# A change to a kernel

A Trainium2 kernel in raw Bass. Each change is traced through the code before it is run; then its result is given, and at the end why.

## The inputs

The reference program's inputs, by name, type and shape:

~~~text
x: float32 [12500, 128]
src: int32 [212500]
dst: int32 [212500]
edge_type_9: int32 [212500]
L0_gnn_W_msg: float32 [128, 128]
L0_gnn_b_msg: float32 [128]
L0_gnn_edge_embed: float32 [9, 128]
L0_gnn_W_ih: float32 [384, 128]
L0_gnn_W_hh: float32 [384, 128]
L0_gnn_b_ih: float32 [384]
L0_gnn_b_hh: float32 [384]
L1_gnn_eps: float32 []
L1_gnn_W1: float32 [128, 128]
L1_gnn_b1: float32 [128]
L1_gnn_gamma: float32 [128]
L1_gnn_beta: float32 [128]
L1_gnn_W2: float32 [128, 128]
L1_gnn_b2: float32 [128]
~~~

## The kernel

This version passes the check below. Parts that the changes do not touch are left out, as marked.

~~~python
from contextlib import ExitStack
import concourse.bass as bass
from concourse import mybir
N, F, E, TYPES = 12500, 128, 212500, 9
P = 128
BLOCKS = -(-N // P)
NPAD = BLOCKS * P
COLS = 1664
EPAD = COLS * P
TILES = EPAD // P
TPP = TILES // P
STEPS = E // P + BLOCKS
# ... lines 13 to 17 left out
GPC = CH // G
# ... lines 19 to 28 left out
RSLOTS = 4
BODIES = CHUNKS // RSLOTS
# ... lines 31 to 33 left out
SW = SB * P
RW = 136
PIECES, HALVES = 3, 2
TROWS = HALVES * PIECES * TYPES
KEY = F
FAR = 255.0
NBK = BLOCKS + 1
PADNODE = BLOCKS * P
LNG = 7
LNW = LNG * P
LN_TURNS = BLOCKS // LNG
NBUF = 4
NHI, NLO = 13, 8
DCOLS = 8
DPIECE = P
DPIECES = COLS // DPIECE
DROWS, DW = DCOLS * NHI, DCOLS * NLO
DIG_AT = 3
NG = 2
GW = NG * P
TURNS = BLOCKS // NG
ACT_BLOCKS = 46
VG = 4
VGROUPS = (BLOCKS - ACT_BLOCKS) // VG
FIN = 7
WIDE = 4 * P
# ... lines 60 to 67 stand in the diff
SCHUNKS = [-(-(n + BLOCKS) // CH) for n in PASSES]
FIRST_C = [sum(SCHUNKS[:z]) for z in range(NPASS)]
TILES_BY = [sum(PASSES[:z + 1]) for z in range(NPASS)]
# ... lines 71 to 78 stand in the diff
SS = -(-SUMS // P)
ROWS_D = SUMS * P
def pick_phases():
    turns = TURNS // 2
    plan, at = [(0, 1, None, 0, 0), (1, turns, None, 0, 0), (turns, turns + 1, None, 0, 0)], turns + 1
    for z in range(NPASS - 1):
        a = -(-(-(-(TILES_BY[z] + BLOCKS) // CH)) // 2)
        assert at <= a
        plan.append((at, a, None, 0, 0))
        s, n, rate = FIRST_C[z], SCHUNKS[z], SUM_RATE[z]
        plan.append((a, a + 1, s, rate, rate))
        full = n // rate
        plan.append((a + 1, a + full, s + rate, rate, rate))
        at = a + full
        if n % rate:
            plan.append((at, at + 1, s + full * rate, n % rate, rate))
            at += 1
    assert at <= PAIRS
    plan.append((at, PAIRS, None, 0, 0))
    return [p for p in plan if p[1] > p[0]]
PICK_PHASES = pick_phases()
D_OWN = NPASS * DW
D_BLK = D_OWN + NPASS * NLO
D_COL = D_BLK + NPASS * DROWS
# ... lines 103 to 107 left out
for _name, _width in (("ident", P), ("ones", P), ("before", P), ("iota", P), ("iota_p", 1), ("thr", NBK), ("node", NBK),
                      ("blk", NBK), ("step", SS), ("done", SS), ("lneps", 1), ("bneps", 1), ("pad", RW),
# ... lines 110 to 112 left out
def build_gnn(nc, x, edges, dst_next, weights, bias_cols, embed, b_msg, b2, eps1, consts, out):
    f32, i32, bf16 = mybir.dt.float32, mybir.dt.int32, mybir.dt.bfloat16
    ALU, ACT, AX = mybir.AluOpType, mybir.ActivationFunctionType, mybir.AxisListType
    ds = bass.ds
    ctx = ExitStack()
    with ctx:
# ... lines 119 to 123 left out
        def S(name):
            if name not in held:
                held[name] = ctx.enter_context(nc.semaphore(name))
            return held[name]
        def wait(engine, name, value):
            if not isinstance(value, int) or value > 0:
# ... lines 130 to 132 left out
        table_d = nc.dram_tensor("msg_table", (NPAD + 1, F), f32).ap()
# ... lines 134 to 136 left out
        sumrow_d = nc.dram_tensor("sum_block_offsets", (SS * P,), i32).ap()
        loc_d = nc.dram_tensor("step_targets", (SW, P), bf16).ap()
        rows_d = nc.dram_tensor("rows_by_src", (ROWS_D, RW), f32).ap()
        x1_d = nc.dram_tensor("x_after_layer0", (NPAD, F), f32).ap()
        H = sb("H", [P, NPAD])
        Y = sb("Y", [P, NPAD + (G - 1) * P])
# ... lines 143 to 173 left out
        lastrow = rowtab[64:65, GROUPS + TGROUPS:GROUPS + TGROUPS + 2 * NPASS * BLOCKS].rearrange("p (a b) -> p a b", a=2)
        base_s = sb("base_s", [P, NPASS, NBK])
# ... lines 176 to 185 left out
        viol = H[:, 0:COLS]
        tile_lt = viol[:, 0:NBK * TPP].rearrange("p (b t) -> p b t", t=TPP)
        blktmp = Y[:, 7 * COLS:7 * COLS + 1024].bitcast(bf16)[:, 0:SB * (BLOCKS - 1)] \
            .rearrange("p (s b) -> p s b", s=SB)
        fld = [Y[:, k * SW:(k + 1) * SW] for k in range(7)]
        fldi = [v.bitcast(i32) for v in fld]
# ... lines 192 to 196 left out
        digits = ranked[:, :, :].rearrange("p a c -> p (a c)")
# ... lines 198 to 200 left out
        skeys = [stepE[:, 2 * CH * RW + k * G * P:2 * CH * RW + (k + 1) * G * P] for k in range(2)] \
            + [digits[:, 0:G * P], blk1hf.bitcast(f32)[:, 0:G * P]]
# ... lines 203 to 225 left out
        step_at, bstep_s, part_s, boff_s = small(SS), small(SS), small(SS), small(SS, i32)
# ... lines 227 to 237 left out
        mvn = small(BLOCKS * 2)
        sdn, rstdn, nbn = small(BLOCKS), small(BLOCKS), small(BLOCKS)
        fin_mv = small(2)
        lastf = small(BLOCKS)
# ... lines 242 to 246 left out
        def bank(k):
            return ps[:, k, :]
# ... lines 249 to 281 left out
        def sum_loop(engine, body):
            with engine.Fori(0, FBODIES) as j:
                for r in range(RSLOTS):
                    body(j * RSLOTS, j, r)
            for r in range(FCH - FBODIES * RSLOTS):
                body(FBODIES * RSLOTS, FBODIES, r)
# ... lines 288 to 294 left out
        def rows_used(r):
            return 16 * len(range(r, OV, 2)) if r < 2 else 0
# ... lines 297 to 313 left out
        def _(sp):
# ... lines 315 to 318 left out
            def load_x(i):
                sp.dma_start(xbuf[i % NBUF].rearrange("p (b f) -> p b f", f=F), xv[:, i * LNG:(i + 1) * LNG, :]) \
# ... lines 321 to 331 left out
            sp.dma_start(bmsgb, b_msg.rearrange("(a f) -> a f", a=1).to_broadcast([TROWS, F])).then_inc(S("w_in"), 16)
            sp.dma_start(b2b[:, :], b2.rearrange("(a f) -> a f", a=1).to_broadcast([P, F])).then_inc(S("w_in"), 16)
# ... lines 334 to 339 left out
            sp.dma_start(table_d[NPAD:NPAD + 1, :], const("pad")[0:1, 0:F]).then_inc(S("tab_pad"), 16)
# ... lines 341 to 352 left out
            for i in range(LN_TURNS):
# ... lines 354 to 358 left out
                if i == 2:
                    sp.wait_ge(S("packed_ready"), 1)
                    sp.dma_start(fldi[1][:, 0:TILES].rearrange("p (a e) -> p a e", e=P),
# ... lines 362 to 364 left out
                sp.dma_start(table_d[0:NPAD, :].rearrange("(b p) f -> p b f", p=P)[:, i * LNG:(i + 1) * LNG, :],
                             tabt[i % NBUF].rearrange("p (b f) -> p b f", f=F)).then_inc(S(f"tab_out{i % NBUF}"), 16)
            sp.wait_ge(S("loc_ready"), 1)
            sp.dma_start(loc_d.rearrange("(s p) e -> p s e", p=P),
                         fld[1].bitcast(bf16)[:, 0:SW].rearrange("p (s e) -> p s e", e=P)).then_inc(S("loc_out"), 16)
            sp.wait_ge(S("lastrow_set"), 1)
            fixed = 0
            for z in range(NPASS):
                for c in range(USED[z] // CH, SCHUNKS[z]):
                    q = max(0, USED[z] - c * CH)
                    sp.dma_start(rows_d.rearrange("(c p k) w -> c p k w", p=P, k=CH)[FIRST_C[z] + c][:, q:CH, :],
                                 const("pad").unsqueeze(1).to_broadcast([P, CH - q, RW])).then_inc(S("pads_out"), 16)
# ... lines 377 to 386 left out
            def relay(j, r):
# ... lines 388 to 390 left out
                if not isinstance(m, int) or m >= LEAD:
# ... lines 392 to 395 left out
            padded = NPASS * BLOCKS
# ... lines 397 to 416 left out
            def cell_in(i, k):
                sp.dma_start(cell_x[k].rearrange("p (b f) -> p b f", f=F), xv[:, ds(i * NG, NG), :]) \
                    .then_inc(S(f"cell_x{k}"), 16)
            def x1_out(i):
                x1v = x1_d.rearrange("(b p) f -> p b f", p=P)
                sp.wait_ge(S("x1_kept"), i + 1)
                sp.dma_start(x1v[:, ds(i * NG, NG), :], H[:, ds(i * GW, GW)].rearrange("p (b f) -> p b f", f=F)) \
# ... lines 424 to 455 left out
            loc_in(1, 1)
            def feed(j, k, sums, first, own):
                c = j * 2 + k
                if first in FIRST_C:
                    z = FIRST_C.index(first)
                    landed(z)
                    for s, h in ((first, first % 2), (first + 1, 1 - first % 2)):
                        wait(sp, "sum_done", (s - 1) * GPC)
                        srows_in(s, h)
                if not (isinstance(c, int) and c + 2 >= CHUNKS):
                    sp.wait_ge(S("pick_oh"), (c + 1) * GPC)
                    loc_in(c + 2, k)
                for s, h in sums:
                    after = [FIRST_C[z + 1] for z in range(NPASS - 1) if isinstance(s, int) and s < FIRST_C[z + 1]]
                    if not (isinstance(s, int) and s + 2 >= after[0]):
                        sp.wait_ge(S("sum_done"), (s + 1) * GPC)
                        srows_in(s + 2, h)
            pick_loop(sp, feed)
            sp.wait_ge(S("picked"), GROUPS)
            landed(NPASS - 1)
            def rows_in(c, r):
                sp.dma_start(rrows[r].rearrange("p a w -> p (a w)"), rows_v[ds(c + OV, 1), :, :].rearrange("a p w -> (a p) w")) \
                    .then_inc(S(f"rows_in{r}"), 16)
# ... lines 479 to 487 stand in the diff
            fin_in(0)
            def next_rows(j):
                for r in range(RSLOTS):
                    sp.wait_ge(S("sum_done"), ((j - 1) * RSLOTS + r + 3) * GPC + OV * GPC)
                    rows_in(j * RSLOTS + r, r)
            with sp.Fori(1, FBODIES - 1) as j:
                next_rows(j)
                fin_in(j)
            next_rows(FBODIES - 1)
            fin_in(FBODIES - 1, BLOCKS - (FBODIES - 1) * RSLOTS * XB)
            for r in range(FCH - FBODIES * RSLOTS):
                sp.wait_ge(S("sum_done"), ((FBODIES - 1) * RSLOTS + r + 3) * GPC + OV * GPC)
                rows_in(FBODIES * RSLOTS + r, r)
            for i in range(FIN):
                sp.wait_ge(S("out_ready"), -(-((i + 1) * FINW) // WIDE))
                sp.dma_start(ov[:, i * (BLOCKS // FIN):(i + 1) * (BLOCKS // FIN), :],
                             H[:, i * FINW:(i + 1) * FINW].rearrange("p (b f) -> p b f", f=F)).then_inc(S("out_done"), 16)
            sp.wait_ge(S("out_done"), FIN * 16)
        @block.gpsimd
        def _(pool):
            pool.wait_ge(S("flag_set"), 1)
            unsorted = pool.value_load(flag[0:1, 0:1], min_val=0, max_val=1)
            with pool.If(unsorted == 0):
                pool.wait_ge(S("packed_out"), 16)
            with pool.If(unsorted != 0):
                with pool.Fori(0, COLS // G) as n:
                    pool.wait_ge(S("sort_pos"), n + 1)
                    plain(pool)
                    for q in range(G):
                        pool.indirect_dma_start(
                            out=packed_d.rearrange("a (b c) -> (a b) c", c=1),
                            out_offset=bass.IndirectOffsetOnAxis(ap=possl[:, q:q + 1], axis=0),
# ... lines 520 to 524 left out
            for s in range(SB):
                pool.indirect_dma_start(out=fldi[0][:, s * P:(s + 1) * P], out_offset=None, in_=packed_d[:, :],
                                        in_offset=bass.IndirectOffsetOnAxis(ap=tile_i[:, s:s + 1], axis=0)) \
# ... lines 528 to 539 left out
            def gather(b, h):
                pool.wait_ge(S("idx_ready"), b + 1)
                for g in range(BGROUPS):
# ... lines 543 to 546 left out
                    for q in range(G):
                        pool.indirect_dma_start(out=ring[:, r * G + q, 0:F], out_offset=None, in_=table_d[:, :],
                                                in_offset=bass.IndirectOffsetOnAxis(
                                                    ap=idxslot[:, h, g * G + q:g * G + q + 1], axis=0)) \
                            .then_inc(S(f"ring_dma{r}"), 16)
                    if g == BGROUPS // 2 and not (isinstance(b, int) and b == BATCHES - 1):
# ... lines 553 to 564 left out
            def scatter(b, h):
                pool.wait_ge(S("idx_ready"), BATCHES + b + 1)
                for g in range(BGROUPS):
# ... lines 568 to 570 left out
                    for q in range(G):
                        pool.indirect_dma_start(
                            out=rows_d[:, :], out_offset=bass.IndirectOffsetOnAxis(
                                ap=idxslot[:, h, g * G + q:g * G + q + 1], axis=0),
                            in_=ring[:, r * G + q, :], in_offset=None).then_inc(S(f"ring_dma{r}"), 16)
                    if g == BGROUPS // 2 and not (isinstance(b, int) and b == BATCHES - 1):
                        place_idx(b + 1, 1 - h, posE)
            pool.wait_ge(S("pads_out"), 16 * sum(SCHUNKS[z] - USED[z] // CH for z in range(NPASS)) + NPASS * BLOCKS * 32)
# ... lines 579 to 581 left out
            def key_onehots(c0, j, r):
                k = r % 2
                pool.wait_ge(S(f"rows_in{r}"), j * 16 + 16 + rows_used(r))
                pool.wait_ge(S("sum_done"), (c0 + r + 1 + OV) * GPC)
# ... lines 586 to 591 left out
        def _(act):
# ... lines 593 to 604 left out
            def keep_hT(i):
# ... lines 606 to 608 left out
                nc.scalar.copy(H[:, a:a + 512], bank(2 * k))
                nc.scalar.copy(H[:, a + 512:a + LNW], bank(2 * k + 1)[:, 0:LNW - 512]).then_inc(S("hT_ready"), 1)
# ... lines 611 to 636 left out
            def zero_y(a, b):
                m = (b - a) // 512 * 512
                nc.scalar.copy(Y[:, a:a + m].rearrange("p (a b) -> p a b", b=512),
                               zeros_b[:, :].unsqueeze(1).to_broadcast([P, m // 512, 512]))
# ... lines 641 to 705 left out
            def norm1(b):
                return nc.scalar.activation(H[:, ds(b * P, P)], H[:, ds(b * P, P)], ACT.Relu,
# ... lines 708 to 713 left out
            def move_rows(j, r):
# ... lines 715 to 717 left out
                nc.scalar.copy(ring[:, r * G:(r + 1) * G, KEY:KEY + 1], skeyE[:, ds(m * G, G)].unsqueeze(2))
                act.wait_ge(S("picked"), last)
                nc.scalar.copy(ring[:, r * G:(r + 1) * G, 0:F],
                               bank(r % GPC).rearrange("p (q f) -> p q f", f=F)).then_inc(S("row_moved"), 1)
# ... lines 722 to 731 left out
            def key_onehots(c0, j, r):
                k = r % 2
                act.wait_ge(S(f"rows_in{r}"), j * 16 + 16 + rows_used(r))
                act.wait_ge(S("sum_done"), (c0 + r + 1 + OV) * GPC)
# ... lines 736 to 741 left out
                for g in range(GPC):
                    act.wait_ge(S("bank_free"), (c0 + r + OV) * GPC + g + 1)
# ... lines 744 to 760 left out
        def _(dve):
            vs = nc.vector
            seq = [0]
            def link(ins):
                seq[0] += 1
                ins.then_inc(S("dve_seq"), 1)
                dve.wait_ge(S("dve_seq"), seq[0])
# ... lines 768 to 789 left out
            def digit_onehots(i):
                wait(dve, "hist_ps", i - 1)
                a = i * DPIECE
                vs.tensor_tensor(hi_oh[i % 2].rearrange("p (c h) -> p c h", h=NHI),
                                 hi_b[:, a:a + DPIECE].unsqueeze(2).to_broadcast([P, DPIECE, NHI]),
                                 iota_b[:, 0:NHI].unsqueeze(1).to_broadcast([P, DPIECE, NHI]), ALU.is_equal)
                vs.tensor_tensor(lo_oh[i % 2].rearrange("p (c h) -> p c h", h=NLO),
                                 lo_b[:, a:a + DPIECE].unsqueeze(2).to_broadcast([P, DPIECE, NLO]),
                                 iota_b[:, 0:NLO].unsqueeze(1).to_broadcast([P, DPIECE, NLO]), ALU.is_equal) \
# ... lines 799 to 802 left out
            link(vs.tensor_copy(before_b[:, :], const("before")))
# ... lines 804 to 807 left out
            vs.tensor_reduce(vcol, viol, axis=AX.X, op=ALU.add).then_inc(S("viol_summed"), 1)
            link(vs.tensor_copy(tile_end, raw_dst[:, P - 1:COLS:P]))
            dve.wait_ge(S("viol_summed"), 1)
            link(vs.tensor_tensor(tile_lt, tile_end.unsqueeze(1).to_broadcast([P, NBK, TPP]),
                                  const("node").unsqueeze(2).to_broadcast([P, NBK, TPP]), ALU.is_lt))
            vs.tensor_reduce(part_d, tile_lt, axis=AX.X, op=ALU.add).then_inc(S("tiles_counted"), 1)
# ... lines 814 to 829 left out
            with dve.If(unsorted != 0):
# ... lines 831 to 846 left out
                with dve.Fori(0, COLS // G) as n:
                    vs.tensor_tensor(sort_1h, dblk[:, ds(n * G, G)].unsqueeze(1).to_broadcast([P, NBK, G]),
                                     const("blk").unsqueeze(2).to_broadcast([P, NBK, G]), ALU.is_equal).then_inc(S("sort_oh"), 1)
# ... lines 850 to 852 left out
                    vs.tensor_reduce(possl, sort_mul.rearrange("p b q -> p q b"), axis=AX.X, op=ALU.add)
# ... lines 854 to 856 left out
            def step_blocks(first, bstep, tmp):
                link(vs.tensor_tensor(tmp, const("step")[:, 0:SB].unsqueeze(2).to_broadcast([P, SB, BLOCKS - 1]),
                                      first[:, 1:BLOCKS].unsqueeze(1).to_broadcast([P, SB, BLOCKS - 1]), ALU.is_ge))
                link(vs.tensor_reduce(bstep, tmp, axis=AX.X, op=ALU.add))
            vs.memset(bank(6)[:, 0:NPASS * DW], 0.0)
# ... lines 862 to 872 left out
            link(vs.tensor_tensor(tile_cmp, part_d[:, 1:BLOCKS].unsqueeze(1).to_broadcast([P, G, BLOCKS - 1]),
                                  tile_thr.unsqueeze(2).to_broadcast([P, G, BLOCKS - 1]), ALU.is_lt))
            link(vs.tensor_reduce(tiles_at, tile_cmp, axis=AX.X, op=ALU.add))
# ... lines 876 to 899 left out
            def digit_fields():
                dve.wait_ge(S("packed_in"), 16)
                link(vs.tensor_scalar(packed, fldi[1][:, 0:TILES], 28, None, ALU.logical_shift_right))
                link(vs.tensor_copy(hi_b, packed))
                link(vs.tensor_scalar(packed, fldi[1][:, 0:TILES], 25, NLO - 1, ALU.logical_shift_right, ALU.bitwise_and))
# ... lines 905 to 916 left out
            link(vs.tensor_tensor(digits[0:DROWS, 0:NPASS * DW].rearrange("p (z w) -> p z w", w=DW),
                                  bank(6)[0:DROWS, 0:NPASS * DW].rearrange("p (z w) -> p z w", w=DW),
                                  const("diag")[0:DROWS, :].unsqueeze(1).to_broadcast([DROWS, NPASS, DW]), ALU.mult))
            nc.vector.sem_inc(S("hist_read"), 1)
            LOC, SRC, VAL = fld[4], fld[3], fld[5]
            v3 = lambda a: a.rearrange("p (s e) -> p s e", e=P)
            dve.wait_ge(S("packed_in"), 16)
            link(vs.tensor_scalar(fldi[2][:, 0:TILES], fldi[1][:, 0:TILES], 18, None, ALU.logical_shift_right))
            vs.tensor_copy(SRC[:, 0:TILES], fldi[2][:, 0:TILES]).then_inc(S("field"), 1)
            dve.wait_ge(S("field"), 1)
            dve.wait_ge(S("step_tiles_in"), SB * 16)
            own = digits[0:DROWS, D_OWN:D_OWN + NPASS * NLO].rearrange("p (z l) -> p z l", l=NLO)
            link(vs.tensor_reduce(own, digits[0:DROWS, 0:NPASS * DW].rearrange("p (z j l) -> p z l j", l=NLO, z=NPASS),
                                  axis=AX.X, op=ALU.add))
            vs.tensor_tensor(digits[0:DROWS, D_BLK:D_BLK + NPASS * DROWS].rearrange("p (z h l) -> p z h l", l=NLO, z=NPASS),
                             own.unsqueeze(2).to_broadcast([DROWS, NPASS, NHI, NLO]),
                             const("own_hi")[0:DROWS, :].unsqueeze(1).unsqueeze(3).to_broadcast([DROWS, NPASS, NHI, NLO]),
                             ALU.mult).then_inc(S("src_digits"), 1)
            dve.wait_ge(S("fields_moved"), 4)
            dve.wait_ge(S("src_col"), 1)
            vs.tensor_copy(digits[0:DROWS, D_COL:D_COL + NPASS], bank(7)[0:DROWS, 512 - NPASS:512]).then_inc(S("src_counted"), 1)
            link(vs.tensor_scalar(fldi[1], fldi[0], 4, 16383, ALU.logical_shift_right, ALU.bitwise_and))
            link(vs.tensor_tensor(v3(LOC), v3(fldi[1]), boff_f.unsqueeze(2).to_broadcast([P, SB, P]), ALU.subtract))
            link(vs.tensor_scalar(VAL, LOC, 0.0, None, ALU.is_ge))
            link(vs.scalar_tensor_tensor(out=VAL, in0=LOC, scalar=float(P), in1=VAL, op0=ALU.is_lt, op1=ALU.mult))
            link(vs.scalar_tensor_tensor(out=LOC, in0=LOC, scalar=-FAR, in1=VAL, op0=ALU.add, op1=ALU.mult))
            link(vs.tensor_scalar(LOC, LOC, FAR, None, ALU.add))
            vs.tensor_copy(lastf[:, 3:4], LOC[:, 0:1]).then_inc(S("field"), 1)
# ... lines 945 to 954 stand in the diff
                                  const("blk").unsqueeze(1).to_broadcast([P, NPASS, NBK]), ALU.add))
            for z in range(NPASS):
                m = vs.tensor_scalar(base_s[:, z, :], firsts3[:, z, :], float(FIRST_C[z] * CH), float(P), ALU.add, ALU.mult)
            m.then_inc(S("base_s"), 1)
            link(vs.tensor_scalar(fldi[3], fldi[0], 15, None, ALU.bitwise_and))
            vs.tensor_copy(VAL, fldi[3]).then_inc(S("field"), 1)
            lastv = lastrow
            for z in range(NPASS):
                last = firsts3[64:65, z, 1:NBK]
                vs.tensor_scalar(lastv[:, 0, z * BLOCKS:(z + 1) * BLOCKS], last, float(FIRST_C[z] * CH - 1), None, ALU.add)
                link(vs.tensor_scalar(lastv[:, 1, z * BLOCKS:(z + 1) * BLOCKS], last, float(FIRST_C[z] * CH - 2), 0.0,
                                      ALU.add, ALU.max))
            dve.wait_ge(S("starts_ps_s"), 1)
            low = digits[64:65, 0:2 * NPASS * BLOCKS].bitcast(i32).rearrange("p (a b) -> p a b", a=2)
            link(vs.tensor_scalar(low, lastv, CH - 1, None, ALU.bitwise_and))
            link(vs.tensor_scalar(lastv, lastv, 4, 11, ALU.logical_shift_right, ALU.logical_shift_left))
            link(vs.tensor_tensor(lastv, lastv, low, ALU.bitwise_or))
            tmp = fldi[2][:, 0:TILES]
            vs.memset(sblkE[:, TILES:TILES + G], 0.0)
            link(vs.tensor_scalar(tmp, srcI, 7, None, ALU.logical_shift_right))
            link(vs.tensor_copy(sblkE[:, 0:TILES], tmp))
            link(vs.tensor_scalar(tmp, srcI, P - 1, None, ALU.bitwise_and))
            link(vs.tensor_copy(skeyE[:, :], tmp))
            nc.vector.sem_inc(S("fields_read"), 1)
            def step_onehots(c, k):
                wait(dve, "agg_done", (c - 1) * GPC)
                vs.tensor_tensor(type_slots(k), typE[:, ds(c * CH, CH)].unsqueeze(2).unsqueeze(3).to_broadcast([P, CH, PIECES, TYPES]),
                                 iota_ps[:, 0:TYPES].unsqueeze(1).unsqueeze(1).to_broadcast([P, CH, PIECES, TYPES]),
                                 ALU.is_equal)
                vs.tensor_tensor(oh[:, k, :, :], locE[:, ds(c * CH, CH)].unsqueeze(2).to_broadcast([P, CH, P]),
                                 iota_ps.unsqueeze(1).to_broadcast([P, CH, P]), ALU.is_equal).then_inc(S("oh_ready"), 1)
            def block_onehots(n, slot):
                wait(dve, "rank_counted", n - 3)
                vs.tensor_tensor(own_blocks(slot), sblkE[:, ds(n * G, G)].unsqueeze(2).to_broadcast([P, G, NBK]),
                                 blk_ps.unsqueeze(1).to_broadcast([P, G, NBK]), ALU.is_equal).then_inc(S("blk_made"), 1)
            def block_sums(n, slot):
                dve.wait_ge(S("blk_made"), n + 1)
                vs.tensor_reduce(blks[:, slot, :], own_blocks(slot).rearrange("p q b -> p b q"), axis=AX.X, op=ALU.add) \
# ... lines 993 to 995 left out
            def group_offsets(c, row=steprow, regs=regs):
                vs.load(regs, row[0:1, ds(c * CH, CH)].rearrange("p (g q) -> p g q", q=G)[:, :, 0])
                return [dve.snap(r, min_val=0, max_val=(BLOCKS - 1) * P) for r in regs]
            def layer0(j, k, ranks=True):
                c = j * 2 + k
                offs = group_offsets(c)
                for g in range(GPC):
                    n = c * GPC + g
                    if ranks:
                        dve.wait_ge(S("rank_ps"), n + 1)
                        own_ranks = ranked[:, g % 2, :].rearrange("p (q b) -> p q b", q=G)
                        vs.tensor_tensor(own_ranks, rank_ps.unsqueeze(1).to_broadcast([P, G, NBK]), own_blocks(g), ALU.mult) \
# ... lines 1008 to 1010 left out
                        vs.tensor_reduce(posE[:, ds(n * G, G)], own_ranks, axis=AX.X, op=ALU.add)
                        block_sums(n + 1, (g + 1) % G)
                    if g == 2 and not (isinstance(c, int) and c == CHUNKS - 1):
                        step_onehots(c + 1, 1 - k)
                    if isinstance(n, int) and n == 0:
                        dve.wait_ge(S("y_zero"), 1)
                    dve.wait_ge(S("agg_done"), n + 1)
                    wait(dve, "agg_added", n)
                    yb = Y[:, ds(offs[g], 512)]
                    vs.tensor_tensor(yb, yb, bank(1 + g), ALU.add).then_inc(S("agg_added"), 1)
            dve.wait_ge(S("steprow_in"), 64)
            dve.wait_ge(S("fields_moved"), 12)
            for k in range(NBUF):
                dve.wait_ge(S(f"tab_out{k}"), len(range(k, LN_TURNS, NBUF)) * 16)
            vs.tensor_copy(iota_ps, iota_f)
            vs.memset(ring[:, :, F:RW], 0.0).then_inc(S("ring_tails"), 1)
            link(vs.tensor_copy(blk_ps, const("blk")))
            step_onehots(0, 0)
            block_onehots(0, 0)
            block_sums(0, 0)
            nc.vector.sem_inc(S("lastrow_set"), 1)
            for k in range(2):
                layer0(0, k)
            with dve.Fori(1, TCHUNKS // 2) as j:
# ... lines 1035 to 1047 stand in the diff
                pos, own = posE[:, q:TILES:G], sblkE[:, q:TILES:G]
                ta, tb = digits[:, 0:TGROUPS].bitcast(i32), blk1hf[:, 0:2 * TGROUPS].bitcast(i32)
                for a in range(q):
                    link(vs.tensor_tensor(ta, own, sblkE[:, a:TILES:G], ALU.is_equal))
                    link(vs.tensor_tensor(pos, pos, ta, ALU.add))
                vs.tensor_scalar(ta, pos, 127, 4, ALU.bitwise_and, ALU.logical_shift_left)
                link(vs.tensor_scalar(tb, pos, 7, CH - 1, ALU.logical_shift_right, ALU.bitwise_and))
                link(vs.tensor_tensor(ta, ta, tb, ALU.bitwise_or))
                link(vs.tensor_scalar(tb, pos, 11, 11, ALU.logical_shift_right, ALU.logical_shift_left))
                link(vs.tensor_tensor(pos, ta, tb, ALU.bitwise_or))
            for c in range(TCHUNKS, CHUNKS):
                layer0(c // 2, c % 2, ranks=False)
                if c - TCHUNKS < G:
                    positions(c - TCHUNKS)
                if c - TCHUNKS == G - 1:
                    nc.vector.sem_inc(S("posE_ready"), 1)
                    sum_blocks()
            def cell_turn(i, k, j=None):
                first, last = (i, i) if isinstance(i, int) else (4, TURNS - 1)
                o = 1 - k
                gate, blend, add = last < TURNS, first >= 1 and last - 1 < TURNS, first >= 2 and last - 2 < TURNS
                var, keep = first >= 3 and last - 3 < TURNS, first >= 4
                if keep:
# ... lines 1071 to 1077 left out
                if blend:
                    dve.wait_ge(S("cand"), i)
                    wait(dve, "hn_ps", i - 2)
                    vs.tensor_tensor(hnbuf[o], H[:, ds((i - 1) * GW, GW)], nbuf[o], ALU.subtract).then_inc(S("cell_h"), 1)
# ... lines 1082 to 1087 left out
                if var:
                    dve.wait_ge(S("x1_kept"), i - 2)
                    plain(dve)
                    for b in range(NG):
                        m = vs.bn_stats(stats[:, b * 6:(b + 1) * 6], H[:, ds((i - 3) * GW + b * P, P)])
                    m.then_inc(S("bn2"), 1)
                if add:
                    dve.wait_ge(S("hn_ps"), i - 1)
                    dve.wait_ge(S(f"cell_x{k}"), j * 16)
                    vs.tensor_tensor(H[:, ds((i - 2) * GW, GW)], cell_x[k], bank(4 + k)[:, 0:GW], ALU.add) \
# ... lines 1098 to 1116 left out
            def norm_scaled(i):
                v = H[:, (ACT_BLOCKS + i * VG) * P:(ACT_BLOCKS + (i + 1) * VG) * P]
# ... lines 1119 to 1123 left out
            def norm_relu(i):
                v = H[:, (ACT_BLOCKS + i * VG) * P:(ACT_BLOCKS + (i + 1) * VG) * P]
# ... lines 1126 to 1144 left out
            def sum_keys(s, k, g):
                if g == 0:
                    dve.wait_ge(S(f"rows_in{k}"), rows_turn(s, k))
                wait(dve, "sum_done", (s - 1) * GPC + g + 1)
                vs.tensor_tensor(skeys[g].rearrange("p (q e) -> p q e", e=P),
                                 srows[k][:, g * G:(g + 1) * G, KEY:KEY + 1].to_broadcast([P, G, P]),
                                 iota_f.unsqueeze(1).to_broadcast([P, G, P]), ALU.is_equal).then_inc(S("key_oh_v"), 1)
            def sum_add(s, g, offs):
                n = s * GPC + g
                dve.wait_ge(S("sum_done"), n + 1)
                wait(dve, "bank_free", n)
                yb = Y[:, ds(offs[g], 512)]
                vs.tensor_tensor(yb, yb, bank(GPC + g), ALU.add).then_inc(S("bank_free"), 1)
            def picks_and_sums(j, k, sums, first, own):
                layer1_pick(j, k)
                if own:
                    own_rows(j * 2 + k, k)
                offs = []
                for i, (s, h) in enumerate(sums):
                    offs.append(group_offsets(s, sumrow, (regs, regs_o)[i % 2]))
                    for g in range(GPC):
                        sum_keys(s, h, g)
                        if i:
                            sum_add(sums[i - 1][0], g, offs[i - 1])
                for g in range(GPC if sums else 0):
                    sum_add(sums[-1][0], g, offs[-1])
            dve.wait_ge(S("steprow_in"), 96)
            pick_loop(dve, picks_and_sums)
            def key_onehots(c0, j, r, piece):
                k = r % 2
                dve.wait_ge(S(f"rows_in{r}"), j * 16 + 16 + rows_used(r))
                dve.wait_ge(S("sum_done"), (c0 + r + 1 + OV) * GPC)
                a, b = (piece * 2 + 1 if piece else 0), piece * 2 + 3
                vs.tensor_tensor(oh[:, k, a:b, :], rrows[r][:, a:b, KEY:KEY + 1].to_broadcast([P, b - a, P]),
                                 iota_f.unsqueeze(1).to_broadcast([P, b - a, P]), ALU.is_equal).then_inc(S("key_oh_v"), 1)
# ... lines 1180 to 1186 stand in the diff
            def layer1_sum(c0, j, r):
                offs = group_offsets(c0 + r + OV, sumrow)
                for g in range(GPC):
                    n = (c0 + r + OV) * GPC + g
                    if g < V_PIECES and not (isinstance(c0, int) and c0 + r == FCH - 1):
                        if r < RSLOTS - 1:
                            key_onehots(c0, j, r + 1, g)
                        else:
                            key_onehots(c0 + RSLOTS, j + 1, 0, g)
                    dve.wait_ge(S("sum_done"), n + 1 + 2 * GPC)
                    dve.wait_ge(S("bank_free"), n + 2 * GPC)
                    yb = Y[:, ds(offs[g], 512)]
                    vs.tensor_tensor(yb, yb, bank(r % 2 * GPC + g), ALU.add).then_inc(S("bank_free"), 1)
                if not (isinstance(j, int) and j == 0):
                    add_b2(j - 1, r)
            dve.wait_ge(S("picked"), GROUPS)
            nc.vector.sem_inc(S("bank_free"), 2 * GPC)
            for piece in range(V_PIECES):
                key_onehots(0, 0, 0, piece)
            for r in range(RSLOTS):
                layer1_sum(0, 0, r)
            with dve.Fori(1, FBODIES) as j:
                for r in range(RSLOTS):
                    layer1_sum(j * RSLOTS, j, r)
            for r in range(FCH - FBODIES * RSLOTS):
                layer1_sum(FBODIES * RSLOTS, FBODIES, r)
            def lin1_stats(i, k, w):
                w = w if w == WIDE else N - (WTURNS - 1) * WIDE
                dve.wait_ge(S("lin1"), i + 1)
                vs.bn_stats(fin_stats[:, ds(i * 6, 6)], Y[:, ds(i * WIDE, w)]).then_inc(S("lin1_stats"), 1)
            wide_loop(dve, lin1_stats)
            dve.wait_ge(S("lin1_stats"), WTURNS)
            link(vs.bn_aggr(fin_mv, fin_stats))
            vs.tensor_scalar(negmu, fin_mv[:, 0:1], -1.0, None, ALU.mult)
            nc.vector.sem_inc(S("fin_var"), 1)
            dve.wait_ge(S("bsd_ready"), 1)
            link(vs.reciprocal(brs, bsd))
            link(vs.tensor_tensor(scale_c, brs, bcol[:, 7:8], ALU.mult))
            vs.scalar_tensor_tensor(out=shift_c, in0=negmu, scalar=scale_c, in1=bcol[:, 8:9],
                                    op0=ALU.mult, op1=ALU.add).then_inc(S("bn_ready"), 1)
            def final(i, k, w):
                dve.wait_ge(S("lin2_ps"), i + 1)
                o = H[:, ds(i * WIDE, w)]
# ... lines 1230 to 1233 left out
        def _(pe):
# ... lines 1235 to 1241 left out
            with pe.If(unsorted != 0):
# ... lines 1243 to 1245 left out
                mm(sort_ps, ident, start_d.unsqueeze(2).to_broadcast([P, NBK, G]), start=True, stop=True)
# ... lines 1247 to 1258 left out
            def messages(i):
                pe.wait_ge(S("hT_ready"), i + 1)
                wait(pe, "tab_ready", i)
                for b in range(LNG):
                    o = mm(bank(4 + b // 4)[:, b % 4 * P:(b % 4 + 1) * P],
                           H[:, i * LNW + b * P:i * LNW + (b + 1) * P], wT[:, 0, :], start=True, stop=True)
                o.then_inc(S("m_ready"), 1)
            def digit_counts(i):
                pe.wait_ge(S("hist_oh"), i + 1)
                z = sum(i * P >= t for t in TILES_BY)
                for a in range(DPIECE // DCOLS):
                    m = mm(bank(6)[0:DROWS, z * DW:(z + 1) * DW], hi_oh[i % 2][:, a * DROWS:(a + 1) * DROWS],
                           lo_oh[i % 2][:, a * DW:(a + 1) * DW], start=False, stop=True, skip_group_check=True)
                m.then_inc(S("hist_ps"), 1)
            for i in range(LN_TURNS + 1):
                if i < LN_TURNS:
                    hT(i)
                if i == 1:
                    pe.wait_ge(S("w_in"), 176)
                    pe.wait_ge(S("step_tables"), 1)
                    nc.tensor.transpose(bank(7)[0:TABR, 0:P], tables_f[:, :], ident).then_inc(S("tables_T"), 1)
                if i >= 1:
                    messages(i - 1)
                if i >= DIG_AT:
                    digit_counts(i - DIG_AT)
            for i in range(LN_TURNS + 1 - DIG_AT, DPIECES):
                digit_counts(i)
            pe.wait_ge(S("hist_read"), 1)
            for f, (src_f, need) in enumerate(((fld[3], 1), (fld[4], 2), (fld[5], 3))):
                pe.wait_ge(S("field"), need)
# ... lines 1289 to 1295 stand in the diff
                for a in range(4):
                    if f >= 2:
                        pe.wait_ge(S("fields_moved"), (f - 2) * 4 + a + 1)
                    for s in range(a * 4, min(a * 4 + 4, SB if f else TB)):
                        o = nc.tensor.transpose(bank((f % 2) * 4 + a)[:, s % 4 * P:(s % 4 + 1) * P],
                                                src_f[:, s * P:(s + 1) * P], ident)
                    o.then_inc(S("fields_T"), 1)
                if f == 0:
                    pe.wait_ge(S("tab_ready"), LN_TURNS)
                    pe.wait_ge(S("src_digits"), 1)
                    for z in range(NPASS):
                        m = mm(bank(7)[0:DROWS, 512 - NPASS + z:512 - NPASS + z + 1],
                               digits[0:DROWS, D_BLK + z * DROWS:D_BLK + (z + 1) * DROWS], ones_f[0:DROWS, 0:1],
                               start=True, stop=True)
                    m.then_inc(S("src_col"), 1)
            regs = [pe.alloc_register(f"step_off{q}") for q in range(CH)]
            slots = [pe.alloc_register(f"step_slot{q}") for q in range(CH)]
            def step_offsets(c, row=steprow):
                nc.tensor.load(regs, row[0:1, ds(c * CH, CH)])
            def step_slots(c):
                nc.tensor.load(slots, slotrow[:, ds(c * CH, CH)])
            def wait_tiles(name, n):
                pe.wait_ge(S(name), pe.value_load(needrow[:, ds(n, 1)], min_val=1, max_val=TGROUPS))
            def rel(g, q):
                first = pe.snap(regs[g * G], min_val=0, max_val=(BLOCKS - 1) * P)
                own = pe.snap(regs[g * G + q], min_val=0, max_val=(BLOCKS - 1) * P)
                return nc.s_assert_within(pe.snap(own - first), 0, q * P,
                                          skip_runtime_bounds_check_because="consecutive steps' blocks differ by 0 or 1")
            def sum_rows(g, k, n):
                for q in range(G):
# ... lines 1326 to 1328 left out
                    mm(o, oh[:, k, s, :], ringf[:, ds(tile, F)], start=False, stop=True, skip_group_check=True)
# ... lines 1330 to 1347 left out
            def layer0(j, k, ranks=True, fresh=None):
# ... lines 1349 to 1352 left out
                for g in range(GPC):
                    n = c * GPC + g
                    count_types(g, k, n)
                    if ranks:
                        if not isinstance(n, int) or n > 0:
                            pe.wait_ge(S("rank_read"), n)
                            rank_after((g + 3) % G).then_inc(S("rank_counted"), 1)
                        if fresh is not None and g == 0:
                            mm(rank_ps, ident, base_s[:, fresh, :], start=True, stop=True)
# ... lines 1362 to 1370 left out
            pe.wait_ge(S("base_s"), 1)
            for z in range(NPASS):
                a, b = (TILES_BY[z] - PASSES[z]) // (2 * CH), TILES_BY[z] // (2 * CH)
# ... lines 1374 to 1388 left out
            def gates(i, k):
                pe.wait_ge(S("msg_moved"), i + 1)
                wait(pe, "cand_in", i - 1)
                msg, h = Y[:, ds(i * GW, GW)], H[:, ds(i * GW, GW)]
# ... lines 1393 to 1416 left out
            def h2T(c, k):
                wait(pe, "h2_done", c - 1)
                for b in range(NG):
                    m = nc.tensor.transpose(bank(4 + k)[:, b * P:(b + 1) * P], H[:, ds(c * GW + b * P, P)], ident)
                m.then_inc(S("h2_ps"), 1)
            picked_ps = ps[:, 0:GPC, :].rearrange("p a b -> p (a b)")
            def picks(j, k, own):
# ... lines 1424 to 1428 left out
                for g in range(GPC):
# ... lines 1430 to 1432 left out
                    for q in range(G):
                        off = pe.snap(regs[g * G + q], min_val=0, max_val=(BLOCKS - 1) * P)
                        slot = pe.snap(slots[g * G + q], min_val=0, max_val=(CH - 1) * P)
                        m = mm(picked_ps[:, ds(slot, P)], pick[g][:, q * P:(q + 1) * P], H[:, ds(off, P)],
                               start=False, stop=True, skip_group_check=True)
                    m.then_inc(S("picked"), 1)
            def overlapped_sum(s, h):
                step_offsets(s, sumrow)
                for g in range(GPC):
                    pe.wait_ge(S("key_oh_v"), s * GPC + g + 1)
                    wait(pe, "bank_free", (s - 1) * GPC + g + 1)
                    mm(bank(GPC + g)[:, P:], zeros_b[:, 0:P], zeros_b[:, P:], start=True, stop=True)
                    for q in range(G):
                        o = bank(GPC + g)[:, 0:P] if q == 0 else ps[:, GPC + g, ds(rel(g, q), P)]
                        m = mm(o, srows[h][:, g * G + q, 0:F], skeys[g][:, q * P:(q + 1) * P],
                               start=q == 0, stop=True, skip_group_check=True)
                    m.then_inc(S("sum_done"), 1)
            def picks_and_sums(j, k, sums, first, own):
                picks(j, k, own)
                if first == 0:
                    pe.wait_ge(S("h2_done"), TURNS)
                for s, h in sums:
                    overlapped_sum(s, h)
            pe.wait_ge(S("steprow_in"), 96)
            pe.wait_ge(S("h2_act"), ACT_BLOCKS // 2)
            pe.wait_ge(S("h2_vec"), VGROUPS)
            pick_loop(pe, picks_and_sums, TURNS // 2)
            def layer1_sum(c0, j, r):
                k = r % 2
                step_offsets(c0 + r + OV, sumrow)
                for g in range(GPC):
                    if g * G < OH_V:
                        pe.wait_ge(S("key_oh_v"), (c0 + r + 1) * V_PIECES + OV * GPC)
                    if (g + 1) * G > OH_V:
                        pe.wait_ge(S("key_oh_p"), c0 + r + 1)
                    if (g + 1) * G > OH_V + OH_P:
                        pe.wait_ge(S("key_oh_a"), c0 + r + 1)
                    pe.wait_ge(S("bank_zero"), (c0 + r) * GPC + g + 1)
                    for q in range(G):
                        s = g * G + q
                        o = bank(r % 2 * GPC + g)[:, 0:P] if q == 0 else ps[:, r % 2 * GPC + g, ds(rel(g, q), P)]
                        m = mm(o, rrows[r][:, s, 0:F], oh[:, k, s, :], start=False, stop=True, skip_group_check=True)
                    m.then_inc(S("sum_done"), 1)
            pe.wait_ge(S("bank_clear"), TGROUPS + GPC)
            nc.tensor.sem_inc(S("sum_done"), 2 * GPC)
            sum_loop(pe, layer1_sum)
            pe.wait_ge(S("bank_free"), (ALLC + 2) * GPC)
            def lin1(i, k, w):
                wait(pe, "lin1", i - WSLOTS + 1)
                mm(bank(4 + k)[:, 0:w], wT[:, 7, :], Y[:, ds(i * WIDE, w)], start=True, stop=True).then_inc(S("lin1_ps"), 1)
            wide_loop(pe, lin1)
            def lin2(i, k, w):
                pe.wait_ge(S("z_ready"), i + 1)
                wait(pe, "out_ready", i - WSLOTS + 1)
                for b in range(w // P):
                    m = mm(bank(k)[:, b * P:(b + 1) * P], fin_z[k][:, b * P:(b + 1) * P], wT[:, 8, :], start=True, stop=True)
                m.then_inc(S("lin2_ps"), 1)
            wide_loop(pe, lin2)
def shape_constants(np):
    c = np.zeros((P, CF_W), np.float32)
    def put(name, value):
        a, w = CF[name]
        c[:, a:a + w] = value
    put("ident", np.eye(P))
    put("ones", 1.0)
    put("before", np.triu(np.ones((P, P)), 1))
    put("iota", np.arange(P))
    put("iota_p", np.arange(P)[:, None])
    put("thr", np.arange(NBK) - 0.5)
    put("node", np.arange(NBK) * P - 0.5)
    put("blk", np.arange(NBK))
    steps = np.arange(SS) * P + np.arange(P)[:, None]
    put("step", steps)
    put("done", -(BLOCKS - 1.0) * sum((steps >= FIRST_C[z] * CH) for z in range(1, NPASS)))
# ... lines 1507 to 1514 left out
def kernel(x, src, dst, edge_type_9, L0_gnn_W_msg, L0_gnn_b_msg, L0_gnn_edge_embed, L0_gnn_W_ih, L0_gnn_W_hh,
# ... lines 1516 to 1524 left out
    mats = [a(L0_gnn_W_msg)] + [w_ih[k * F:(k + 1) * F] for k in range(3)] + [w_hh[k * F:(k + 1) * F] for k in range(3)] \
        + [a(L1_gnn_W1), a(L1_gnn_W2)]
    b_ih, b_hh = a(L0_gnn_b_ih).reshape(3, F), a(L0_gnn_b_hh).reshape(3, F)
    arrays = {
        "in_x": np.concatenate([a(x), np.zeros((NPAD - N, F), np.float32)]),
        "in_edges": np.stack([edge_rows(dst, PADNODE), edge_rows(src, PADNODE), edge_rows(edge_type_9, 0)]),
        "in_dst_next": edge_rows(a(dst)[1:], PADNODE),
        "in_weights": np.ascontiguousarray(np.concatenate([m.T for m in mats], axis=1)),
        "in_bias_cols": np.ascontiguousarray(np.stack([*b_ih, *b_hh, a(L1_gnn_b1), a(L1_gnn_gamma), a(L1_gnn_beta)], axis=1)),
# ... lines 1534 to 1541 left out
    out = nc.dram_tensor("out_x", (NPAD, F), mybir.dt.float32, kind="ExternalOutput").ap()
# ... lines 1543 to 1545 left out
~~~

## The check

Each version is built for the chip and then run in the instruction-level simulator with its race detector on. The run must end, and the outputs must be finite and agree with the reference within bounds. A version can fail by a data race, a semaphore race, a deadlock, NaN or inf, wrong values, a read of memory that it has not written, or a refusal by the build. The simulator fills memory that was never written with NaN and refuses most reads of bytes that still belong to an earlier tile.

## Change 1, to the kernel above

~~~diff
--- before.py
+++ after.py
@@ -60,8 +60,8 @@
 WTURNS = -(-NPAD // WIDE)
 WSLOTS = 4
 FINW = NPAD // FIN
-PASSES = (896, 512, 256)
-SUM_RATE = (4, 6)
+PASSES = (896, 384, 256, 128)
+SUM_RATE = (6, 4, 8)
 NPASS = len(PASSES)
 PADS = EPAD - E
 USED = [n + BLOCKS for n in PASSES[:-1]] + [(PASSES[-1] * P - PADS) // P + BLOCKS]
@@ -71,8 +71,9 @@
 OV = FIRST_C[-1]
 FCH = SCHUNKS[-1]
 FBODIES = FCH // RSLOTS
-XB = 5
+XB = 10
 XLAST = (BLOCKS - (FBODIES - 1) * RSLOTS * XB) // (FCH - FBODIES * RSLOTS)
+XPIECES = 16 * -(-BLOCKS // XB)
 XPARTS = (FBODIES - 1) * RSLOTS + FCH - FBODIES * RSLOTS
 ALLC = OV + FCH
 SUMS = ALLC * CH
@@ -479,9 +480,10 @@
             x1v = x1_d.rearrange("(b p) f -> p b f", p=P)
             ov = out.rearrange("(b p) f -> p b f", p=P)
             def fin_in(i, n=RSLOTS * XB):
-                for h in range(2):
-                    sp.dma_start(H[:, ds(i * (RSLOTS * XB * F) + h * (n // 2 * F), n // 2 * F)].rearrange("p (b f) -> p b f", f=F),
-                                 x1v[:, ds(i * (RSLOTS * XB) + h * (n // 2), n // 2), :]).then_inc(S("fin_x"), 16)
+                for a in range(0, n, XB):
+                    w = min(XB, n - a)
+                    sp.dma_start(H[:, ds(i * (RSLOTS * XB * F) + a * F, w * F)].rearrange("p (b f) -> p b f", f=F),
+                                 x1v[:, ds(i * (RSLOTS * XB) + a, w), :]).then_inc(S("fin_x"), 16)
             sp.wait_ge(S("sum_done"), OV * GPC)
             for r in range(RSLOTS):
                 rows_in(r, r)
@@ -945,10 +947,10 @@
             vs.tensor_copy(fld[1].bitcast(bf16)[:, 0:SW], LOC).then_inc(S("loc_ready"), 1)
             dve.wait_ge(S("starts_ps_s"), 1)
             dve.wait_ge(S("fields_moved"), 8)
-            early = NPASS - 1
-            starts, firsts = fldi[1][:, 896:896 + NPASS * NBK], fld[1][:, 1200:1200 + NPASS * NBK]
+            early = 2
+            starts, firsts = fldi[1][:, 896:896 + NPASS * NBK], fld[1][:, 1300:1300 + NPASS * NBK]
             vs.tensor_copy(starts[:, 0:early * NBK], bank(7)[:, 256:256 + early * NBK])
-            link(vs.tensor_copy(starts[:, early * NBK:], bank(3)[:, 256:256 + NBK]))
+            link(vs.tensor_copy(starts[:, early * NBK:], bank(3)[:, 256:256 + (NPASS - early) * NBK]))
             link(vs.tensor_scalar(starts, starts, 7, None, ALU.logical_shift_right))
             firsts3 = firsts.rearrange("p (z b) -> p z b", b=NBK)
             link(vs.tensor_tensor(firsts3, starts.rearrange("p (z b) -> p z b", b=NBK),
@@ -1035,13 +1037,16 @@
                 for k in range(2):
                     layer0(j, k)
             def sum_blocks():
-                tmp = digits.bitcast(bf16)[:, 0:SS * (BLOCKS - 1)].rearrange("p (s b) -> p s b", s=SS)
+                cuts = (0, SS // 2, SS)
                 vs.tensor_scalar(step_at, const("step"), float(P), None, ALU.mult)
                 link(vs.tensor_copy(bstep_s, const("done")))
                 for z in range(NPASS):
-                    link(vs.tensor_tensor(tmp, step_at.unsqueeze(2).to_broadcast([P, SS, BLOCKS - 1]),
-                                          base_s[:, z, 1:BLOCKS].unsqueeze(1).to_broadcast([P, SS, BLOCKS - 1]), ALU.is_ge))
-                    link(vs.tensor_reduce(part_s, tmp, axis=AX.X, op=ALU.add))
+                    for a, b in zip(cuts, cuts[1:]):
+                        tmp = digits.bitcast(bf16)[:, 0:(b - a) * (BLOCKS - 1)].rearrange("p (s b) -> p s b", s=b - a)
+                        link(vs.tensor_tensor(tmp, step_at[:, a:b].unsqueeze(2).to_broadcast([P, b - a, BLOCKS - 1]),
+                                              base_s[:, z, 1:BLOCKS].unsqueeze(1).to_broadcast([P, b - a, BLOCKS - 1]),
+                                              ALU.is_ge))
+                        link(vs.tensor_reduce(part_s[:, a:b], tmp, axis=AX.X, op=ALU.add))
                     link(vs.tensor_tensor(bstep_s, bstep_s, part_s, ALU.add))
                 vs.tensor_scalar(boff_s, bstep_s, float(P), None, ALU.mult).then_inc(S("src_tables"), 1)
             def positions(q):
@@ -1180,7 +1185,7 @@
             b2_blocks = b2b[:, :].unsqueeze(1)
             def add_b2(i, r):
                 if r == 0:
-                    dve.wait_ge(S("fin_x"), i * 32 + 32)
+                    dve.wait_ge(S("fin_x"), XPIECES if isinstance(i, int) and i == FBODIES - 1 else i * 64 + 64)
                 w = XLAST if isinstance(i, int) and i == FBODIES - 1 else XB
                 v = H[:, ds(i * (RSLOTS * XB * F) + r * w * F, w * F)].rearrange("p (b f) -> p b f", f=F)
                 vs.tensor_tensor(v, v, b2_blocks.to_broadcast([P, w, F]), ALU.add).then_inc(S("b2_added"), 1)
@@ -1289,7 +1294,7 @@
                 if f == 1:
                     pe.wait_ge(S("src_counted"), 1)
                     for z in range(NPASS):
-                        o = bank(7)[:, 256 + z * NBK:256 + (z + 1) * NBK] if z < NPASS - 1 else bank(3)[:, 256:256 + NBK]
+                        o = bank(7 if z < 2 else 3)[:, 256 + z % 2 * NBK:256 + (z % 2 + 1) * NBK]
                         m = mm(o, digits[0:DROWS, D_COL + z:D_COL + z + 1].to_broadcast([DROWS, P]),
                                const("before")[0:DROWS, 0:NBK], start=True, stop=True)
                     m.then_inc(S("starts_ps_s"), 1)
~~~

### Trace

1. The diff, hunk by hunk.
 - `PASSES` and `SUM_RATE`: four passes instead of three. `NPASS`, `USED`, `SCHUNKS`, `FIRST_C`, `TILES_BY`, `PICK_PHASES`, the `D_*` columns, `base_s` and `lastrow` all follow.
 - `XB = 10`, `XPIECES` added: the block count of a piece and the `fin_x` total, for `fin_in` and `add_b2`.
 - `fin_in`: pieces of at most `XB` blocks, each adding 16 to `fin_x`.
 - `starts`/`firsts`: `fld[1]` columns and banks 7 and 3.
 - `sum_blocks`: `tmp` in `digits`, worked in two cuts.
 - `add_b2`: new `fin_x` wait values.
 - PE, `f == 1`: starts of z 0 and 1 in bank 7, z 2 and 3 in bank 3.

2. Constants. BLOCKS = 98 and NBK = 99. The masks and shifts (`CH - 1` with shift 4) give CH = 16, with G = 4 and GPC = 4. `SCHUNKS` = 63, 31, 23, 15; `FIRST_C` = 0, 63, 94, 117; OV = 117, FCH = 15, FBODIES = 3 with 3 chunks over. ALLC = 132, SUMS = 2112, SS = 17. `TILES_BY` = 896, 1280, 1536, 1664. `USED` = 994, 482, 354, 222.

3. Do the phases fit? `CHUNKS` is on a left-out line. STEPS = 1660 + 98 = 1758 suggests 110 chunks and 55 pairs, and the old plan also ended at 48 + 6 + 1 = 55.
 - z = 0: a = 32, 63 sums at rate 6, full 10, remainder 3, at = 43.
 - z = 1: a = 44, 31 at rate 4, full 7, remainder 3, at = 52.
 - z = 2: a = ceil(103/2) = 52, 23 at rate 8, full 2, remainder 7, at = 55.
 The asserts read 25 <= 32, 43 <= 44, 52 <= 52 and 55 <= 55, the same end the old plan reached. They hold.

4. Does a looped `feed` load rows of the next pass too early? In a loop phase `s` is not an int, so `srows_in(s + 2, h)` always runs. It stays inside the pass only if the remainder is at least 2. Remainders 3, 3, 7 satisfy that. All rates are even, so each slot's parity is fixed per trip. Phase starts 6, 60, 67, 91, 102 and 110 are not in `FIRST_C`, so `landed(z)` fires only at 0, 63 and 94. Slots start at parity 0, 1, 0, and `rows_used` gives 59 and 58 loads for OV = 117, which matches.

5. Can `landed(2)` at pair 52 wait on picks that come later? Rows of tiles below 1536 need steps below 1536 + 98 = 1634. Pairs 0 to 51 cover 104 * 16 = 1664 steps, 30 spare. The old z = 1 had 1506 against 1536, also 30 spare, and its `loc_in` for the next pair was likewise already issued one pair before. The body of `landed` is left out. The printed lines form no cycle.

6. Histogram and PE loops. `digit_counts` changes z at i = 7, 10, 12, since 896, 1280 and 1536 are multiples of 128. Bank 6 uses 4 * 64 = 256 columns. The layer-0 ranges are 0–28, 28–40, 40–48, 48–52, all whole. `digits` has 2 * 396 = 792 columns: D_OWN = 256, D_BLK = 288, D_COL = 704, end 708. It fits. `low` takes 2 * 4 * 98 = 784 columns and overwrites D_COL on partition 64; `dve.wait_ge(S("starts_ps_s"), 1)` precedes it, so the PE's reads are complete.

7. PSUM starts. z = 0, 1 go to bank 7 columns 256–354 and 355–453; z = 2, 3 go to the same columns of bank 3. The f = 1 transposes in bank 7 take s = 12, 13, columns 0–255. Bank 7's 508–511 were copied out before `src_counted`. Does the PE write bank 3 while ACT still empties f = 0 from it? DVE passes `fields_moved` 4 before `src_counted`, and the PE waits on that. Does the PE's f = 2 write meet DVE's read of bank 3? f = 2 needs `field` 3, incremented after the linked copy of `starts`. And bank 7: DVE waits for `fields_moved` 8. Each matmul uses `start=True`; the Trainium skill's PSUM page says this clears bits, not data, so z = 3 leaves z = 2's values intact.

8. `fld[1]` columns. LOC in bf16 fills 1792 * 2 bytes = 896 words. `starts` is 896–1291 and `firsts` 1300–1695, below 1792. The copies are 198 wide on both sides: early * NBK = 198 and (4 - 2) * 99 = 198. No overlap.

9. `lastrow` ends at 440 + 416 + 784 = 1640. `rowtab`'s width is left out; a step row of 1760 columns or a sum row of 2112 would already exceed that, but nothing printed decides where those rows lie.

10. `sum_blocks`. One piece would need 17 * 97 = 1649 bf16 elements against 1584. The cuts 0, 8, 17 need 776 and 873. Every tensor op in the loop is linked, so the second comparison cannot overwrite `tmp` before the first reduce has finished, and `part_s` is full before `bstep_s` adds it. Counts up to 97 are exact. `done` subtracts 97 per completed earlier pass, now over three boundaries. Bases stay below 2112 * 128 = 270336, exact in fp32 and below 2^24.

11. `fin_in` by hand. i = 0: pieces at blocks 0, 10, 20, 30, `fin_x` 64. `sp.Fori(1, 2)` gives i = 1: blocks 40–79, `fin_x` 128. i = 2 with n = 98 - 80 = 18: widths 10 and 8 at blocks 80 and 90, `fin_x` 160. XPIECES = 16 * 10 = 160. `add_b2`: i = 0 waits 64, i = 1 waits 128, each adding 4 * 10 blocks; i = 2 waits 160 with XLAST = 18 // 3 = 6 over r = 0, 1, 2. All 98 blocks are covered; adds are 8 + 3 = 11 = XPARTS.

12. Can a `fin_x` wait be met by other increments? `fin_in(1)` follows `next_rows(1)`, whose last wait is (3 + 3) * 4 + OV * 4. With the extra 2 * GPC that means chunk 3 is summed; nothing proves DVE has passed `fin_x` 64. The Trainium skill's DMA page says DMAs of one issuer do not complete in order, so a late piece of `fin_in(0)` might be replaced in the count. The earlier version has two pieces per turn, the same gate and waits of 32 * i + 32, the same doubt, and it got through the check. The doubt is not introduced here; it stays as a small risk.

13. Are the wider `H` writes safe? `fin_in(0)` now fills blocks 0–39 at once. SP has waited for `picked` GROUPS and `sum_done` OV * GPC, so the PE's picks from `H` are finished. Output DMAs read `H` only after `out_ready`.

14. Final sums. Row slots wait for chunk c - 4, the tail r = 0..2 uses base (3 - 1) * 4 = 8, and DVE, SP and `sum_loop` agree on 3 bodies and 3 extra chunks. SBUF growth is about 2 KB per partition at most by the printed sizes (base_s 396 B, a few SS columns, longer sum row); the total cannot be formed.

15. Weighing. No printed line gives a certain fault. The riskiest new accesses are bank 3's second start table, closed by `src_counted` and the linked copy before `field` 3, and the `fin_x` count, whose pattern the passing version shares. Left-out widths and `landed` leave some doubt. The forecast is a pass.

Verdict before the run: it passes the check (chance of passing: 77 in 100).

### Result

The version failed with a semaphore race.

~~~text
SemaphoreRace: PE (I-53608) increments semaphore 152:sum_done from 468 to 476 and is not ordered after DVE (I-12616)'s wait for it >= 465, which can be met by PE (I-53477) (incremented it to 465) and also by this update: on hardware the wait may pass after either.
~~~

## Trying a fix

With OV = 117 and GPC = 4, the PE's update from 468 to 476 is `nc.tensor.sem_inc(S("sum_done"), 2 * GPC)`, and the DVE's wait for 465 is `sum_add(116, 0)`. The PE's last `bank_free` wait, 464, proves only `sum_add(115, 3)`. The last phase formerly held 3 sums at rate 6, likely all in half k = 0, so the last picks' `pick_oh` carried the DVE's waits to the PE. `SUM_RATE = (6, 4, 8)` leaves 7 sums at rate 8, likely 4 and 3, so sum 116 follows the last picks. The PE's bonus increment must follow the matmul increments up to 468. A PE wait on `sum_done` supplies that for SP's wait for 468 too; a `bank_free` wait for 468 would race with the DVE's own bonus of 8.

~~~diff
--- before.py
+++ after.py
@@ -1480,4 +1480,5 @@
                     m.then_inc(S("sum_done"), 1)
             pe.wait_ge(S("bank_clear"), TGROUPS + GPC)
+            pe.wait_ge(S("sum_done"), OV * GPC)
             nc.tensor.sem_inc(S("sum_done"), 2 * GPC)
             sum_loop(pe, layer1_sum)
~~~

The wait for 468 counts only the overlapped sums' matmuls, already issued by the PE, so it cannot deadlock and no later update can meet it early. The bonus of 8 then follows every increment that the DVE's waits for 465 to 468 and SP's wait for 468 count. The DVE's `bank_free` bonus already follows all PE waits up to 464. What remains is a hidden fault, such as `fin_x` or a left-out line in the final phase. Chance of passing: 80 in 100.

The patched version passed the check.

The pass confirms that the PE's missing wait was the fault. It does not confirm the split of 7 sums into 4 and 3, which rests on the left-out `pick_loop`; the patched version was not run on a chip. The patch cures the fault and keeps the whole change. The PE can no longer post the bonus, or begin the sums that follow it, while its own last overlapped sums are in flight. The check asked for no other mend; its pass does not settle the `fin_x` doubt of step 12 for a chip.

## Why change 1 failed

For a wait for at least a count, an increment that the wait did not count is safe when it is ordered after the wait, or after the increments that the wait counted. PE's bulk increment was ordered after neither. Before the change, DVE's later picks likely followed the closing adds, and PE's picks waited for them.

On a chip it is unclear. The Trainium skill's PSUM page lets a sequencer increment overtake matmuls in flight, which would release a read of unfinished sums. Whether `bank_clear` excludes that is not printed.

The trace in hindsight. Step 14's counts hold, but it checked "Final sums" only as slots and body counts. It never set `nc.tensor.sem_inc(S("sum_done"), 2 * GPC)` against DVE waits still pending from the overlapped sums. Step 12 mentioned "the extra 2 * GPC" but used it only to place `fin_in(1)`.

Steps 3 and 4 had the decisive numbers: remainder 7 at rate 8, ending at pair 55. They tested only loads, parity and the asserts. The printed `for g in range(GPC if sums else 0): sum_add(sums[-1][0], g, offs[-1])` ends a turn with the pending waits. If that turn is the last, DVE has only `picked` left before its own `sem_inc`, and `picked` is incremented by PE's picks, not by these sums. How `pick_loop` splits the sums is left out, but the possibility of this open edge could have been seen before the run.

Step 12 left the `fin_x` doubt as a small risk, but it discounted the doubt by the earlier version's likeness, which is no ordering argument. Step 15 then listed only bank 3 and `fin_x` as the riskiest accesses, so the forecast of a pass never weighed the bulk increment. The patched version keeps the `fin_x` lines unchanged and passed.

To carry over. When a schedule change moves semaphore-counted work into the last turn before a bulk `sem_inc` on the same semaphore, find the wait that orders that increment after every consumer's pending wait, or after the increments that those waits count. Do the same for the credit going the other way.
